# Transformer layer: cross-attention, chunked decay attention and mixture-of-experts feed-forward

A Trainium2 kernel in Tile, and a series of changes to it. Each change is traced through the code, then its result is given.

`phase_x` normalizes and transposes `x` into `hT`, quantizes it, and `queries` writes normalized queries to `qxD` in DRAM. A loop over 64 (batch, group) pairs then runs as a software pipeline: `stage_k` makes keys on the tensor engine, `stage_v` and `stage_b` their scales, `stage_s` the softmax and DMA transposes into `pT`, and `stage_o` the output for two groups. `load`, `load_n` and `load_q` bring in the next batch, and slices of the generator `attend` (self-attention) are woven in from the `todo` list. Tile derives the waits between tile accesses; tiles of one tag take its slots in code order, and a tag of `wk`, `cx` or `po` without its own `bufs` has two slots. Later phases do the projection, the decay attention and the expert layer.

## The inputs

The reference program's inputs, by name, type and shape:

~~~text
x: float32 [8, 64, 512]
ctx_2048: float32 [8, 1601, 512]
L0_xattn_ln_w: float32 [512]
L0_xattn_ln_b: float32 [512]
L0_xattn_wq: float32 [2048, 512]
L0_xattn_wq_scale: float32 []
L0_xattn_q_in_scale: float32 [512]
L0_xattn_wqx: float32 [2048, 512]
L0_xattn_wqx_scale: float32 []
L0_xattn_qx_in_scale: float32 [512]
L0_xattn_wk: float32 [1024, 512]
L0_xattn_wk_scale: float32 []
L0_xattn_k_in_scale: float32 [512]
L0_xattn_wv: float32 [1024, 512]
L0_xattn_wv_scale: float32 []
L0_xattn_v_in_scale: float32 [512]
L0_xattn_w_kv_x: float32 [2048, 512]
L0_xattn_qln_w: float32 [128]
L0_xattn_qln_b: float32 [128]
L0_xattn_kln_w: float32 [128]
L0_xattn_kln_b: float32 [128]
L0_xattn_qxln_w: float32 [128]
L0_xattn_qxln_b: float32 [128]
L0_xattn_kxln_w: float32 [128]
L0_xattn_kxln_b: float32 [128]
L0_xattn_wproj: float32 [512, 4096]
L0_xattn_proj_w_scale: float32 []
L0_xattn_proj_in_scale: float32 []
L0_xattn_proj_smooth: float32 [4096]
L0_attn_w_qkv: float32 [512, 8192]
L0_attn_w_z: float32 [512, 4096]
L0_attn_w_b: float32 [512, 32]
L0_attn_w_a: float32 [512, 32]
L0_attn_conv_w: float32 [8192, 4]
L0_attn_dt_bias: float32 [32]
L0_attn_a_log: float32 [32]
L0_attn_norm_w: float32 [128]
L0_attn_w_out: float32 [4096, 512]
L0_ffn_gate_w: float32 [8, 512]
L0_ffn_w1: float32 [8, 1024, 512]
L0_ffn_w2: float32 [8, 512, 1024]
L0_ffn_w3: float32 [8, 1024, 512]
~~~

## The kernel

This version passes the check below. Parts that the changes do not touch are left out, as marked.

~~~python
import math
from contextlib import ExitStack
import concourse.bass as bass
import concourse.tile as tile
from concourse import mybir
from concourse.masks import make_identity
F32 = mybir.dt.float32
F16 = mybir.dt.float16
BF = mybir.dt.bfloat16
U16 = mybir.dt.uint16
AF = mybir.ActivationFunctionType
ALU = mybir.AluOpType
AX = mybir.AxisListType
PSUM = bass.MemoryType.PSUM
DRAM = bass.MemoryType.DRAM
B, S, H, G, D, SC = 8, 64, 512, 8, 128, 1601
NTOK = B * S
TCH = [(t, min(128, SC - t)) for t in range(0, SC, 128)]
NT = len(TCH)
KBLK = [(0, 404), (404, 404), (808, 404), (1212, 389)]
SCP = NT * 128
ISQ = 1.0 / math.sqrt(D)
WS = 64.0
PSC = 1024.0
class Kern:
    CAP = 192
    def __init__(self, nc, tc, I, out, dbg=None):
        self.nc, self.tc, self.I, self.out, self.dbg = nc, tc, I, out, dbg or {}
        self.uid = 0
    def t(self, pool, shape, dt, tag, bufs=None):
        self.uid += 1
        kw = {} if bufs is None else {"bufs": bufs}
        return pool.tile(shape, dt, tag=tag, name=f"{tag}_{self.uid}", **kw)
    def dump(self, name, ap, where=None):
        if name in self.dbg:
            d = self.dbg[name]
            self.nc.sync.dma_start(d if where is None else d[where], ap)
    def rsqrt(self, pool, src, shape, tag):
        o = self.t(pool, shape, F32, tag)
        n = 1
        for s in shape[1:]:
            n *= s
        if len(shape) == 2:
            e = self.mhalf[: shape[0], :n]
        else:
            e = self.mhalf[: shape[0], :n].rearrange("p (a b) -> p a b", a=shape[1])
        self.nc.gpsimd.tensor_tensor(o, src, e, ALU.pow)
        return o
    def consts(self, pool):
        nc = self.nc
        self.ident = self.t(pool, [128, 128], F32, "ident")
        make_identity(nc, self.ident)
        self.mhalf = self.t(pool, [128, 64], F32, "mhalf")
        nc.gpsimd.memset(self.mhalf, -0.5)
        self.ones = self.t(pool, [128, 1], F16, "ones16")
        nc.gpsimd.memset(self.ones, 1.0)
    def col(self, pool, name, n, tag):
        t = self.t(pool, [128, n], F32, tag)
        self.nc.scalar.dma_start(t, self.I[name])
        return t
    def bc(self, pool, name, n, tag):
        t = self.t(pool, [128, n], F32, tag)
        self.nc.scalar.dma_start(t, self.I[name].broadcast_to([128, n]))
        return t
    def layer_stats(self, sp, x, n, eps, tag, bias_scale=1.0):
        nc = self.nc
        st = self.t(sp, [128, n, 6], F32, tag + "st")
        mv = self.t(sp, [128, n, 2], F32, tag + "mv")
        for c in range(n):
            nc.vector.bn_stats(st[:, c, :], x[:, c, :])
        for c in range(n):
            nc.vector.bn_aggr(mv[:, c, :], st[:, c, :])
        ve = self.t(sp, [128, n], F32, tag + "ve")
        nc.vector.tensor_scalar(ve, mv[:, :, 1], 1.0, eps, ALU.mult, ALU.add)
        rs = self.rsqrt(sp, ve, [128, n], tag + "rs")
        return mv, rs
    def normalize(self, out, x, mv, rs, n):
        for c in range(n):
            self.nc.vector.tensor_scalar(
                out[:, c, :], x[:, c, :], mv[:, c, 0:1], rs[:, c : c + 1], ALU.subtract, ALU.mult
            )
    def fp8(self, pool, y, out, shape, tag):
        nc = self.nc
        nc.vector.tensor_scalar(y, y, -448.0, None, ALU.max)
        e = self.t(pool, shape, BF, tag + "e", bufs=1)
        nc.vector.tensor_scalar(e.bitcast(U16), y.bitcast(U16), 0x7F80, None, ALU.bitwise_and)
        m = self.t(pool, shape, F32, tag + "m", bufs=1)
        nc.vector.tensor_scalar(m, e, 2.0**-6, 1.5 * 2.0**20, ALU.max, ALU.mult)
        s = self.t(pool, shape, F32, tag + "s", bufs=1)
        nc.vector.tensor_tensor(s, y, m, ALU.add)
        nc.gpsimd.tensor_tensor(out, s, m, ALU.subtract)
    def phase_x(self):
        nc, tc, I = self.nc, self.tc, self.I
        GP = 2
        f2 = lambda x: x.rearrange("p a b -> p (a b)")
        with ExitStack() as c:
            P = lambda n, b, **k: c.enter_context(tc.tile_pool(name=n, bufs=b, **k))
# ... lines 98 to 103 left out
            wsc = {n: self.bc(one, f"L0_xattn_w{n}_scale", 1, "wsc" + n) for n in names}
            lnw = {n: self.col(one, f"L0_xattn_{n}ln_w", 1, "lnw" + n) for n in ("qx", "q", "k", "kx")}
            lnb = {n: self.col(one, f"L0_xattn_{n}ln_b", 1, "lnb" + n) for n in ("qx", "q", "k", "kx")}
            rsm = self.col(one, "L0_xattn_proj_smooth", 32, "rsm")
            nc.vector.reciprocal(rsm, rsm)
            nc.vector.tensor_scalar(rsm, rsm, 1.0 / (PSC * WS), None, ALU.mult)
            kw, kb = lnw["kx"], lnb["kx"]
            kb2 = [self.t(one, [128, 1], F16, f"kb{i}") for i in range(2)]
            nc.scalar.copy(kb2[0], kb)
            nc.vector.tensor_tensor(kb2[1], kb, kb2[0], ALU.subtract)
            def split_kv(j):
                for ic in range(4):
                    st = self.t(wk, [128, 8, 128], F32, "s")
                    nc.sync.dma_start(
                        f2(st), I["L0_xattn_w_kv_x"][ic * 128 : (ic + 1) * 128, j * 1024 : (j + 1) * 1024]
                    )
                    if j == 0:
                        m = self.t(sm, [128, 8], F32, "wm")
                        nc.vector.tensor_reduce(m, st, AX.X, ALU.add)
                        nc.vector.tensor_scalar(m, m, 1.0 / 128, None, ALU.mult)
                        nc.vector.tensor_tensor(st, st, m.unsqueeze(2).broadcast_to([128, 8, 128]), ALU.subtract)
                    hl = [self.t(wk, [128, 8, 128], F16, f"P{i}", bufs=1) for i in range(2)]
                    nc.scalar.activation(hl[0], st, AF.Copy, scale=WS)
                    nc.vector.scalar_tensor_tensor(out=hl[1], in0=st, scalar=WS, in1=hl[0], op0=ALU.mult, op1=ALU.subtract)
                    for i in range(2):
                        nc.sync.dma_start(self.kvD[j, :, :, i, ic, :].rearrange("g p d -> p g d"), hl[i])
            def load_kv(j, g):
                w = self.t(cx, [128, 2, 4, 128], F16, "wkx" if j == 0 else "wvx")
                nc.sync.dma_start(w, self.kvD[j, g])
                return w
            xc = [self.t(wk, [128, 2, 512], F32, f"pT{i}") for i in range(2)]
            for k in range(4):
                nc.sync.dma_start(xc[k // 2][:, k % 2, :], I["x"][k * 128 : (k + 1) * 128, :])
            for _ in range(2):
                for i in range(2):
                    mv, rs = self.layer_stats(sm, xc[i], 2, 1e-5, "la")
                    self.normalize(xc[i], xc[i], mv, rs, 2)
            hT = [self.t(wk, [128, 2, 512], F32, f"pT{i}") for i in range(2)]
            for ic in range(4):
                p = self.t(po, [128, 4, 128], F32, "po")
                for k in range(4):
                    nc.tensor.transpose(p[:, k, :], xc[k // 2][:, k % 2, ic * 128 : (ic + 1) * 128], self.ident)
                nc.scalar.activation(
                    hT[ic // 2][:, ic % 2, :], f2(p), AF.Identity, scale=lw[:, ic : ic + 1], bias=lb[:, ic : ic + 1]
                )
                nc.sync.dma_start(self.hTD[:, ic, :], hT[ic // 2][:, ic % 2, :])
            def quantize(name, src=None):
                rsc = self.t(sm, [128, 4], F32, "rsc")
                nc.vector.reciprocal(rsc, isc[name])
                xq = self.t(one, [128, 4, 512], F16, "xq" + name)
                for ic in range(4):
                    for o in (slice(0, 256), slice(256, 512)):
                        if src:
                            h = src[ic // 2][:, ic % 2, o]
                        else:
                            h = self.t(wk, [128, 256], F32, "sq32", bufs=1)
                            nc.sync.dma_start(h, self.hTD[:, ic, o])
                        y = self.t(wk, [128, 256], BF, "ybf", bufs=1)
                        nc.vector.tensor_scalar(y, h, rsc[:, ic : ic + 1], 448.0, ALU.mult, ALU.min)
                        self.fp8(wk, y, xq[:, ic, o], [128, 256], "fo")
                return xq
            def norm_heads(p, name, n, q):
                st, mv = self.t(sm, [128, 4, 6], F32, "lst"), self.t(sm, [128, 4, 2], F32, "lmv")
                for a in range(n):
                    nc.vector.bn_stats(st[:, a, :], p[:, a, :])
                for a in range(n):
                    nc.vector.bn_aggr(mv[:, a, :], st[:, a, :])
                ve, nm = self.t(sm, [128, 4], F32, "lve"), self.t(sm, [128, 4], F32, "lnm")
                for a, w in ((slice(0, n), wsc[name]),) if name != "qk" else ((slice(0, 2), wsc["q"]), (slice(2, 3), wsc["k"])):
                    nc.vector.tensor_scalar(ve[:, a], mv[:, a, 1], w, w, ALU.mult, ALU.mult)
                nc.vector.tensor_scalar(ve[:, :n], ve[:, :n], 1e-5, None, ALU.add)
                rs = self.rsqrt(sm, ve[:, :n], [128, n], "lrs")
                for a, w in ((slice(0, n), wsc[name]),) if name != "qk" else ((slice(0, 2), wsc["q"]), (slice(2, 3), wsc["k"])):
                    nc.vector.tensor_scalar(rs[:, a], rs[:, a], w, None, ALU.mult)
                nc.vector.scalar_tensor_tensor(out=nm[:, :n], in0=mv[:, :n, 0], scalar=-1.0, in1=rs, op0=ALU.mult, op1=ALU.mult)
                for a in range(n):
                    nc.scalar.activation(q[:, a, :], p[:, a, :], AF.Identity, scale=rs[:, a : a + 1], bias=nm[:, a : a + 1])
            def parts(w, l, wst, s):
                nc.scalar.activation(w, wst, AF.Identity, scale=s)
                nc.vector.scalar_tensor_tensor(out=l, in0=wst, scalar=s, in1=w, op0=ALU.mult, op1=ALU.subtract)
            def queries(ob, xq):
                W = [self.t(wk, [128, 4, 512], F16, f"w{i}", bufs=1) for i in range(2)]
                for o in (slice(0, 256), slice(256, 512)):
                    wst = self.t(wk, [128, 4, 256], F32, "wst", bufs=1)
                    nc.sync.dma_start(
                        wst, I["L0_xattn_wqx"][:, ob * 512 + o.start : ob * 512 + o.stop].rearrange("(c p) o -> p c o", p=128)
                    )
                    for ic in range(4):
                        parts(W[0][:, ic, o], W[1][:, ic, o], wst[:, ic, :], isc["qx"][:, ic : ic + 1])
                for k in range(4):
                    p = self.t(psc, [128, 4, 128], F32, "psc")
                    for ic in range(4):
                        for j in range(2):
                            nc.tensor.matmul(
                                f2(p), xq[:, ic, k * 128 : (k + 1) * 128], W[j][:, ic, :],
                                start=(ic == 0 and j == 0), stop=(ic == 3 and j == 1),
                            )
                    q = self.t(wk, [128, 4, 128], F32, "pT1")
                    norm_heads(p, "qx", 4, q)
                    p2 = self.t(po, [128, 4, 128], F32, "po")
                    for a in range(4):
                        nc.tensor.transpose(p2[:, a, :], q[:, a, :], self.ident)
                    n32 = self.t(wk, [128, 2, 4, 64], F32, "oT0")
                    nc.scalar.activation(
                        n32, p2.rearrange("p a (b s) -> p b a s", b=2), AF.Identity, scale=lnw["qx"], bias=lnb["qx"]
                    )
                    st = [self.t(wk, [128, 2, 4, 64], F16, f"sqk{i}", bufs=1) for i in range(2)]
                    nc.scalar.copy(st[0], n32)
                    nc.gpsimd.tensor_tensor(st[1], n32, st[0], ALU.subtract)
                    for i in range(2):
                        nc.sync.dma_start(
                            self.qxD[2 * k : 2 * k + 2, i, :, ob * 4 : ob * 4 + 4, :].rearrange("b d h s -> d b h s"), st[i]
                        )
            xq, GW = {}, {}
            def group_weights(g):
                W = [self.t(wk, [128, 4, 512], F16, f"w{i}", bufs=1) for i in range(2)]
                for n, o, m in (("q", 0, 256), ("k", 256, 128), ("v", 384, 128)):
                    wst = self.t(wk, [128, 4, 256], F32, "wst", bufs=1)
                    nc.sync.dma_start(
                        wst[:, :, :m], I[f"L0_xattn_w{n}"][:, g * m : (g + 1) * m].rearrange("(c p) o -> p c o", p=128)
                    )
                    for ic in range(4):
                        parts(W[0][:, ic, o : o + m], W[1][:, ic, o : o + m], wst[:, ic, :m], isc[n][:, ic : ic + 1])
                GW[g] = W
            vsc = self.t(one, [128, 1], F32, "vsc")
            nc.vector.tensor_scalar(vsc, wsc["v"], WS, None, ALU.mult)
            spT = [self.t(one, [128, 2, 128], F16, f"spT{i}") for i in range(2)]
            for i in range(2):
                nc.gpsimd.memset(spT[i], 0.0)
            def attend(g, k):
                W = GW[g]
                p = self.t(px, [128, 4, 128], F32, "px")
                for n, o, m in (("q", 0, 2), ("k", 2, 1), ("v", 3, 1)):
                    for ic in range(4):
                        for j in range(2):
                            nc.tensor.matmul(
                                f2(p[:, o : o + m, :]), xq[n][:, ic, k * 128 : (k + 1) * 128], W[j][:, ic, o * 128 : (o + m) * 128],
                                start=(ic == 0 and j == 0), stop=(ic == 3 and j == 1),
                            )
                v = [self.t(wk, [128, 128], F16, f"sv{i}", bufs=1) for i in range(2)]
                nc.scalar.activation(v[0], p[:, 3, :], AF.Identity, scale=vsc)
                nc.vector.scalar_tensor_tensor(out=v[1], in0=p[:, 3, :], scalar=vsc, in1=v[0], op0=ALU.mult, op1=ALU.subtract)
                q = self.t(wk, [128, 3, 128], F32, "sq32", bufs=1)
                norm_heads(p, "qk", 3, q)
                yield
                p = self.t(px, [128, 3, 128], F32, "px")
                for a in range(3):
                    nc.tensor.transpose(p[:, a, :], q[:, a, :], self.ident)
# ... lines 252 to 274 left out
                )
                p = self.t(px, [128, 128], F32, "px")
                nc.tensor.transpose(p, f2(e), self.ident)
                for b2 in range(2):
                    r = slice(b2 * 64, b2 * 64 + 64)
                    self.split(spT[0][r, b2, :], spT[1][r, b2, :], p[r])
                p = self.t(px, [128, 2, 128], F32, "px")
                self.mm3(p, v, spT)
                yield
                self.quant_out(wk, p, 2, rsm[:, 2 * g : 2 * g + 2], 2 * k, 2 * g)
                yield
            cT, cN, qx = {}, {}, {}
            def load(b):
                hs, ls = [], []
                for ic in range(4):
                    h, l = self.t(cx, [128, SC], F16, "cTh", bufs=5), self.t(cx, [128, SC], F16, "cTl", bufs=5)
                    for t0, tn in ((0, 401), (401, 400), (801, 400), (1201, 400)):
                        st = self.t(cx, [128, 512], F32, "cst")[:, :tn]
                        ts = slice(t0, t0 + tn)
                        nc.sync.dma_start(st, I["ctxT"][b, ic * 128 : (ic + 1) * 128, ts])
                        nc.scalar.copy(h[:, ts], st)
                        nc.gpsimd.tensor_tensor(l[:, ts], st, h[:, ts], ALU.subtract)
                    hs.append(h)
                    ls.append(l)
                cT[b] = (hs, ls)
            def load_n(b):
                hs, ls = [], []
                for t0, tn in TCH:
                    st = self.t(cx, [128, 512], F32, "cst")
                    nc.sync.dma_start(st[:tn], I["ctx"][b, t0 : t0 + tn, :])
                    h, l = self.t(cx, [128, 512], F16, "cNh", bufs=14), self.t(cx, [128, 512], F16, "cNl", bufs=14)
                    nc.scalar.copy(h[:tn], st[:tn])
                    nc.gpsimd.tensor_tensor(l[:tn], st[:tn], h[:tn], ALU.subtract)
                    hs.append(h)
                    ls.append(l)
                cN[b] = (hs, ls)
            def load_q(b):
                qx[b] = self.t(cx, [128, 2, 16, 64], F16, "qx", bufs=1)
                nc.sync.dma_start(qx[b], self.qxD[b].rearrange("i d h s -> d i h s"))
            st = {}
            def stage_k(n):
                b, g = divmod(n, G)
                kh, kl = self.t(wk, [128, SC], F16, "kh", bufs=3), self.t(wk, [128, SC], F16, "kl", bufs=3)
                sqh, sql = self.t(wk, [128, SCP], F16, "sqh", bufs=1), self.t(wk, [128, SCP], F16, "sql", bufs=1)
                nc.gpsimd.memset(sqh[:, SC:], 0.0)
                nc.gpsimd.memset(sql[:, SC:], 0.0)
                w = load_kv(0, g)
                for t0, tn in KBLK:
                    p = self.t(pk, [128, 512], F32, "pk")[:, :tn]
                    ts = slice(t0, t0 + tn)
                    for ic in range(4):
                        self.mm3(p, [w[:, i, ic, :] for i in range(2)], [z[ic][:, ts] for z in cT[b]], ic == 0, ic == 3)
                    nc.scalar.activation(kh[:, ts], p, AF.Identity, scale=kw)
                    sq = self.t(wk, [128, 404], F32, "sq")[:, :tn]
                    nc.scalar.activation(sq, p, AF.Square, scale=1.0 / 16)
                    nc.vector.scalar_tensor_tensor(
                        out=kl[:, ts], in0=p, scalar=kw, in1=kh[:, ts], op0=ALU.mult, op1=ALU.subtract
                    )
                    nc.gpsimd.tensor_scalar(sqh[:, ts], sq, 1.0, 0.0, ALU.mult, ALU.add)
                    nc.gpsimd.tensor_tensor(sql[:, ts], sq, sqh[:, ts], ALU.subtract)
                st[n] = dict(kh=kh, kl=kl, sqh=sqh, sql=sql)
            def stage_v(n):
                b, g = divmod(n, G)
                z = st[n]
                p = self.t(pv, [128, 16], F32, "pv")
                for j in range(NT):
                    for i, q in enumerate((z["sqh"], z["sql"])):
                        nc.tensor.matmul(p[:, j : j + 1], q[:, j * 128 : j * 128 + 128], self.ones, start=i == 0, stop=i == 1)
                q2 = qx[b][:, :, 2 * g : 2 * g + 2, :].rearrange("p i h s -> p i (h s)")
                for i, (a, x) in enumerate(((0, 0), (0, 1), (1, 0))):
                    nc.tensor.matmul(p[:, 15:16], q2[:, a, :], kb2[x], start=i == 0, stop=i == 2)
                ve = self.t(sm, [128, NT], F32, "ve")
                nc.vector.tensor_scalar(ve, p[:, :NT], 256.0 / 128, 1e-5 * WS * WS, ALU.mult, ALU.add)
                z["cq"] = self.t(sm, [128, 1], F32, "cq1")
                nc.vector.tensor_scalar(z["cq"], p[:, 15:16], 1.0, None, ALU.mult)
                z["r"] = self.rsqrt(sm, ve, [128, NT], "vr")
            def stage_b(n):
                z = st[n]
                p = self.t(pv, [NT, 128], F32, "pv")
                nc.tensor.transpose(p, z["r"], self.ident)
                rr = self.t(sm, [NT, 128], F32, "rr")
                nc.vector.tensor_copy(rr, p)
                nc.sync.dma_start(self.rsD[n].rearrange("o (j p) -> (o j) p", j=NT), rr)
                rb = self.t(wk, [128, SCP], F32, "rb", bufs=1)
                nc.sync.dma_start(rb, self.rsD[n].broadcast_to([128, SCP]))
                z["rb"] = rb
            def stage_s(n):
                b, g = divmod(n, G)
                z = st[n]
                q2 = qx[b][:, :, 2 * g : 2 * g + 2, :].rearrange("p i h s -> p i (h s)")
                s = self.t(wk, [128, SC], F32, "s")
                mx = self.t(sm, [128, 4], F32, "mx")
                for k, (t0, tn) in enumerate(KBLK):
                    p = self.t(psc, [128, 512], F32, "psc")[:, :tn]
                    ts = slice(t0, t0 + tn)
                    for i, (a, x) in enumerate(((0, "kh"), (0, "kl"), (1, "kh"))):
                        nc.tensor.matmul(p, q2[:, a, :], z[x][:, ts], start=i == 0, stop=i == 2)
                    nc.vector.tensor_tensor_reduce(
                        out=s[:, ts], in0=p, in1=z["rb"][:, ts], scale=1.0, scalar=-3e38, op0=ALU.mult, op1=ALU.max,
                        accum_out=mx[:, k : k + 1],
                    )
                m = self.t(sm, [128, 1], F32, "m")
                nc.vector.tensor_reduce(m, mx, AX.X, ALU.max)
                nc.vector.tensor_tensor(m, m, z["cq"], ALU.add)
                nb = self.t(sm, [128, 1], F32, "nb")
                nc.vector.tensor_scalar(nb, m, z["cq"], -ISQ, ALU.subtract, ALU.mult)
                su = self.t(sm, [128, 1], F32, "su")
                nc.scalar.activation(s, s, AF.Exp, bias=nb, scale=ISQ, accum_out=su)
                nc.vector.reciprocal(su, su)
                nc.vector.tensor_scalar(su, su, PSC, None, ALU.mult)
                P2 = [self.t(wk, [128, SCP], F16, f"P{i}", bufs=1) for i in range(2)]
                for x in P2:
                    nc.gpsimd.memset(x[:, SC:], 0.0)
                nc.vector.tensor_scalar(P2[0][:, :SC], s, su, None, ALU.mult)
                nc.vector.scalar_tensor_tensor(
                    out=P2[1][:, :SC], in0=s, scalar=su, in1=P2[0][:, :SC], op0=ALU.mult, op1=ALU.subtract
                )
                gi = n % GP
                if gi == 0:
                    pT[n // GP] = [self.t(wk, [128, NT, GP, 128], F16, f"pT{i}") for i in range(2)]
                for i in range(2):
                    nc.sync.dma_start_transpose(pT[n // GP][i][:, :, gi, :], P2[i])
                del st[n]
            pT = {}
            def stage_o(j):
                b, g0 = divmod(j * GP, G)
                d = pT.pop(j)
                oT = [self.t(wk, [128, 4, GP, 128], F16, f"oT{i}") for i in range(2)]
                w = [load_kv(1, g0 + gi) for gi in range(GP)]
                for ic in range(4):
                    p = self.t(po, [128, GP, 128], F32, "po")
                    cs = slice(ic * 128, ic * 128 + 128)
                    for k, (t0, tn) in enumerate(TCH):
                        self.mm3(p, [z[k][:tn, cs] for z in cN[b]], [z[:tn, k] for z in d], k == 0, k == NT - 1)
                    nc.scalar.copy(oT[0][:, ic], p)
                    nc.vector.tensor_tensor(oT[1][:, ic], p, oT[0][:, ic], ALU.subtract)
                p = self.t(po, [128, GP, 128], F32, "po")
                for gi in range(GP):
                    for ic in range(4):
                        self.mm3(p[:, gi, :], [w[gi][:, i, ic, :] for i in range(2)], [z[:, ic, gi, :] for z in oT], ic == 0, ic == 3)
                self.quant_out(wk, p, 2 * GP, rsm[:, 16 + 2 * g0 : 16 + 2 * g0 + 2 * GP], b, 16 + 2 * g0)
            split_kv(0)
            load(0)
            xqx = quantize("qx", hT)
            for ob in range(4):
                queries(ob, xqx)
            NN = B * G
            items = [(g, k) for g in range(G) for k in range(4)]
            todo = []
            for g, k in items:
                todo.append((g, k))
            gen = None
            nsteps, total = 0, 4 * len(items)
            for n in range(NN + 5):
                if n < NN:
                    stage_k(n)
                if n == 0:
                    load_n(0)
                    split_kv(1)
                if n - 1 in range(0, NN, G):
                    load_q((n - 1) // G)
                if 0 <= n - 1 < NN:
                    stage_v(n - 1)
                if n % G == 2 and n // G + 1 < B:
                    load(n // G + 1)
                    load_n(n // G + 1)
                if 0 <= n - 2 < NN:
                    stage_s(n - 2)
                if n >= 4 and (n - 4) % GP == GP - 1:
                    stage_o((n - 4) // GP)
                if 0 <= n - 1 < NN:
                    stage_b(n - 1)
                if n == 3:
                    for m in ("q", "k", "v"):
                        xq[m] = quantize(m)
                while n >= 4 and nsteps < total and nsteps < (n - 3) * total / 55:
                    if gen is None:
                        g, k = todo.pop(0)
                        if k == 0:
                            group_weights(g)
                        gen = attend(g, k)
                    next(gen, None)
                    nsteps += 1
                    if nsteps % 4 == 0:
                        next(gen, None)
                        gen = None
    def quant_out(self, pool, po, nh, rsm, b, h0):
        nc = self.nc
        y32 = self.t(pool, [128, 4, 64], F32, "y32", bufs=1)
        pv = po.rearrange("p a (h s) -> p a h s", s=64)
        r = rsm.unsqueeze(1).broadcast_to([128, 2, 2]) if nh == 2 else rsm.rearrange("p (a h) -> p a h", a=2)
        nc.vector.tensor_tensor(
            y32.rearrange("p (a h) s -> p a h s", a=2), pv, r.unsqueeze(3).broadcast_to([128, 2, 2, 64]), ALU.mult
        )
        y = self.t(pool, [128, 4, 64], BF, "ybf", bufs=1)
        nc.vector.tensor_scalar(y, y32, 448.0, None, ALU.min)
        cq = self.t(pool, [128, 4, 64], F16, "cq")
        self.fp8(pool, y, cq, [128, 4, 64], "fo")
        if nh == 2:
            self.nc.sync.dma_start(self.cqD[:, b : b + 2, h0 : h0 + 2, :], cq.rearrange("p (b h) s -> p b h s", b=2))
        else:
            nc.sync.dma_start(self.cqD[:, b, h0 : h0 + nh, :], cq)
    def wblock(self, pool, src, scale, tag="wb", tagw=None, stb=1):
        nc = self.nc
        st = self.t(pool, [128, 4, 512], F32, tag + "s", bufs=stb)
        nc.sync.dma_start(st, src.rearrange("(c p) o -> p c o", p=128))
        tagw = tagw or tag
        h, l = self.t(pool, [128, 4, 512], F16, tagw + "h"), self.t(pool, [128, 4, 512], F16, tagw + "l")
        nc.scalar.activation(h, st, AF.Copy if isinstance(scale, float) else AF.Identity, scale=scale)
        nc.vector.scalar_tensor_tensor(out=l, in0=st, scalar=scale, in1=h, op0=ALU.mult, op1=ALU.subtract)
        return h, l
    def split(self, hi, lo, src, scale=1.0, eng=None):
        nc = self.nc
        if scale == 1.0:
            nc.scalar.copy(hi, src)
            (eng or nc.vector).tensor_tensor(lo, src, hi, ALU.subtract)
        else:
            nc.scalar.activation(hi, src, AF.Copy, scale=scale)
            (eng or nc.vector).scalar_tensor_tensor(out=lo, in0=src, scalar=scale, in1=hi, op0=ALU.mult, op1=ALU.subtract)
    def mm3(self, p, A, Bm, first=True, last=True):
        for n, (a, b) in enumerate(((0, 0), (0, 1), (1, 0))):
            self.nc.tensor.matmul(p, A[a], Bm[b], start=first and n == 0, stop=last and n == 2)
    def ln_T(self, sm, one, pt, x, tag, keep=None, htag=None):
        mv, rs = self.layer_stats(sm, x, 4, 1e-5, tag)
        h = self.t(one, [128, 4, 512], F32, htag or tag + "h", bufs=1)
        self.normalize(h, x, mv, rs, 4)
        hT = [self.t(keep or one, [128, 4, 512], F16, f"{tag}T{i}") for i in range(2)]
        for ic in range(4):
            p = self.t(pt, [128, 4, 128], F32, "pt")
            for k in range(4):
                self.nc.tensor.transpose(p[:, k, :], h[:, k, ic * 128 : (ic + 1) * 128], self.ident)
            self.split(hT[0][:, ic, :], hT[1][:, ic, :], p.rearrange("p a b -> p (a b)"))
        return hT
    def phase_proj(self, x1):
        nc, I = self.nc, self.I
        with ExitStack() as c:
            P = lambda n, b, **k: c.enter_context(self.tc.tile_pool(name=n, bufs=b, **k))
# ... lines 512 to 523 left out
            for blk in range(8):
                W = self.wblock(w, I["L0_xattn_wproj"][blk * 512 : (blk + 1) * 512, :], 1.0)
# ... lines 526 to 538 left out
    def phase_g(self, x1):
        nc, tc, I = self.nc, self.tc, self.I
        CK, CQ, CV, CT = 256.0, 4096.0, 64.0, 64.0
        CM = CQ / CK
        CR = 16.0
        CO = 64.0
        f2 = lambda x: x.rearrange("p a b -> p (a b)")
        with ExitStack() as c:
            P = lambda n, b, **k: c.enter_context(tc.tile_pool(name=n, bufs=b, **k))
# ... lines 548 to 636 left out
            def a_kq(q):
                z = G4[q]
                z["kq"] = [self.t(wk, [128, 4, 2, 512], F16, f"kq{i}", bufs=1) for i in range(2)]
                for y, (kind, cs) in enumerate((("k", CK), ("q", CQ))):
                    W = W0
                    if q + y > 0:
                        W = self.wblock(w, I["L0_attn_w_qkv"][:, (4 - 4 * y + q) * 512 : (5 - 4 * y + q) * 512], WS)
# ... lines 644 to 671 left out
            def a_v(q):
                z = G4[q]
                z["vb"] = []
                for hb in range(2):
                    W = self.wblock(w, I["L0_attn_w_qkv"][:, (8 + 2 * q + hb) * 512 : (9 + 2 * q + hb) * 512], WS)
# ... lines 677 to 686 left out
            def a_z(q):
                for hb in range(2):
                    W = self.wblock(w, I["L0_attn_w_z"][:, (2 * q + hb) * 512 : (2 * q + hb + 1) * 512], WS)
                    for k in range(4):
                        p = self.t(pl, [128, 512], F32, "pl")
                        for ic in range(4):
                            self.mm3(p, [h[:, ic, k * 128 : k * 128 + 128] for h in hT], [x[:, ic, :] for x in W], ic == 0, ic == 3)
                        gz = self.t(wk, [128, 512], F32, "gz")
                        nc.scalar.activation(gz, p, AF.Silu, scale=1.0 / WS)
                        nc.sync.dma_start(self.gzD[k, :, (2 * q + hb) * 512 : (2 * q + hb + 1) * 512], gz)
                        yield
# ... lines 698 to 710 left out
            def decay2(q):
                z = G4[q]
                for k in range(4):
                    d = z["dc"][:, k]
                    nc.gpsimd.tensor_tensor(
                        d, d, z["br"][:, k].rearrange("p h v -> p (h v)").unsqueeze(2).broadcast_to([128, 8, 64]), ALU.mult
                    )
            def stage_b(q, k):
                z = G4[q]
                kq = z["kq"]
                p = self.t(pb, [128, 4, 2, 64], F32, "pb")
                for kh in range(4):
                    for b2 in range(2):
                        ts = slice((2 * k + b2) * 64, (2 * k + b2) * 64 + 64)
                        self.mm3(p[b2 * 64 : b2 * 64 + 64, kh], [x[:, kh, 0, ts] for x in kq], [x[:, kh, :, ts] for x in kq])
                d = z["dc"][:, k].rearrange("p (h v) i -> p h v i", v=2)
                S32, M32 = self.t(wk, [128, 8, 64], F32, "S32"), self.t(wk, [128, 8, 64], F32, "M32")
                for y, x in enumerate((S32, M32)):
                    nc.vector.tensor_tensor(
                        x.rearrange("p (h v) i -> p h v i", v=2), p[:, :, y, :].unsqueeze(2).broadcast_to([128, 4, 2, 64]), d, ALU.mult
                    )
                for b2 in range(2):
                    for x in range(2):
                        r0 = b2 * 64 + x * 32
                        n = k * 4 + b2 * 2 + x
                        nc.sync.dma_start(
                            self.sD[q, n * 8 : n * 8 + 8].rearrange("h a i -> a h i"), S32[r0 : r0 + 32, :, x * 32 : x * 32 + 32]
                        )
                S2 = z["S", k] = self.t(wk, [128, 2, 8, 64], F16, "S2", bufs=5)
                M2 = z["M", k] = self.t(wk, [128, 2, 8, 64], F16, "M2", bufs=5)
                self.split(S2[:, 0], S2[:, 1], S32, CT)
                self.split(M2[:, 0], M2[:, 1], M32, 1.0, nc.gpsimd)
                if q == 1 and k == 1:
                    self.dump("S32", S32)
                    self.dump("M32", M32)
            def stage_c(q):
                SM = self.t(wk, [128, 32, 32], F32, "SM", bufs=1)
                nc.sync.dma_start(SM, self.sD[q])
                eng = nc.gpsimd
                X = self.t(wk, [128, 32, 32], F32, "X", bufs=1)
# ... lines 751 to 769 left out
            def stage_d(q, k):
                z = G4[q]
                n = q * 4 + k
                T, R = Tt[n % 2], Rb[n % 2]
                S2, M2 = z["S", k], z["M", k]
                U = self.t(wk, [128, 2, 8, 32], F16, "U")
# ... lines 776 to 864 left out
            def w_out(q):
                G4[q]["wo"] = [
                    self.wblock(w, I["L0_attn_w_out"][(2 * q + i) * 512 : (2 * q + i + 1) * 512, :], nw, "wb", tagw="wo")
                    for i in range(2)
                ]
# ... lines 870 to 883 left out
            def steps(gen, n):
                return [lambda: next(gen, None)] * n
            def pipe(q):
                gens = [stage_d(q, k) for k in range(4)]
                out = []
                lag = 1 if q == 3 else 2
                for s in range(5 + lag * 3):
                    for k in range(4):
                        if 0 <= s - lag * k < 5:
                            out.append(lambda g=gens[k]: next(g, None))
                return out
# ... lines 895 to 916 left out
    def phase_m(self, x2):
        nc, tc, I = self.nc, self.tc, self.I
        E, CAP, FAR = 8, self.CAP, 10000
        CT = [(t, min(128, CAP - t)) for t in range(0, CAP, 128)]
        with ExitStack() as c:
            P = lambda n, b, **k: c.enter_context(tc.tile_pool(name=n, bufs=b, **k))
# ... lines 923 to 936 left out
    def experts(self, c, x2, keep, hT, ov, cnt, CAP, CT, FAR):
        nc, tc, I = self.nc, self.tc, self.I
        E = 8
        f2 = lambda x: x.rearrange("p a b -> p (a b)")
        P = lambda n, b, **k: c.enter_context(tc.tile_pool(name=n, bufs=b, **k))
        one, sm, w, wk = P("mone", 1), P("msm", 2), P("mw", 3), P("mwk", 2)
        pa, py, pt = P("mpa", 2, space=PSUM), P("mpy", 2, space=PSUM), P("mpt", 2, space=PSUM)
        def weights(e):
            r = {}
            for n in ("w1", "w3"):
                r[n] = [self.wblock(w, I["L0_ffn_" + n][e, :, fb * 512 : (fb + 1) * 512], WS, "wb", n, 3) for fb in range(2)]
            r["w2"] = [self.wblock(w, I["L0_ffn_w2"][e, fb * 512 : (fb + 1) * 512, :], WS, "wb", "w2", 3) for fb in range(2)]
            return r
        W = {0: weights(0)}
# ... lines 951 to 1027 left out
        OT = self.t(one, [128, E, 8, 128], F16, "OT")
        Y = [self.t(one, [128, E, len(CT), 512], F16, f"Y{i}") for i in range(2)]
        def gather(e):
            O = self.t(wk, [128, 4, 256], F16, "O")
# ... lines 1032 to 1093 left out
    def dense(self, c, x2, hT, ov):
        nc, tc, I = self.nc, self.tc, self.I
        P = lambda n, b, **k: c.enter_context(tc.tile_pool(name=n, bufs=b, **k))
# ... lines 1097 to 1099 left out
        for e in range(8):
            hh = [self.t(wk, [128, 8, 512], F16, f"hh{i}") for i in range(2)]
            for fb in range(2):
                W1 = self.wblock(w, I["L0_ffn_w1"][e, :, fb * 512 : (fb + 1) * 512], WS, "wa")
                W3 = self.wblock(w, I["L0_ffn_w3"][e, :, fb * 512 : (fb + 1) * 512], WS, "wc")
                for j in range(4):
                    js = slice(j * 128, j * 128 + 128)
                    pp = []
                    for n, W in ((0, W1), (1, W3)):
                        p = self.t(pa, [128, 512], F32, f"pa{n}")
                        for ic in range(4):
                            self.mm3(p, [x[:, ic, js] for x in W], [h[:, ic, :] for h in hT], ic == 0, ic == 3)
                        pp.append(p)
                    s32 = self.t(wk, [128, 512], F32, "s32")
                    nc.scalar.activation(s32, pp[0], AF.Silu, scale=1.0 / WS)
                    nc.vector.tensor_tensor(s32, s32, pp[1], ALU.mult)
                    self.split(hh[0][:, fb * 4 + j, :], hh[1][:, fb * 4 + j, :], s32)
            W2 = [self.wblock(w, I["L0_ffn_w2"][e, fb * 512 : (fb + 1) * 512, :], WS, "wd") for fb in range(2)]
            for k in range(4):
                p = self.t(py, [128, 512], F32, "py")
                for f in range(8):
                    self.mm3(
                        p, [x[:, f, k * 128 : k * 128 + 128] for x in hh], [x[:, f % 4, :] for x in W2[f // 4]], f == 0, f == 7
                    )
                nc.vector.scalar_tensor_tensor(
                    out=x2[:, k, :], in0=p, scalar=ov[:, k, e : e + 1], in1=x2[:, k, :], op0=ALU.mult, op1=ALU.add
                )
def build(nc, tc, I, out, dbg=None, phases="x0 x1 pj gd mo"):
    k = Kern(nc, tc, I, out, dbg)
    with ExitStack() as c:
        top = c.enter_context(tc.tile_pool(name="const", bufs=1))
        dr = c.enter_context(tc.tile_pool(name="dram", bufs=1, space=DRAM))
        k.consts(top)
        k.qxD = k.t(dr, [8, 2, 128, 16, 64], F16, "qxD")
        k.cqD = k.t(dr, [128, 8, 32, 64], F16, "cqD")
        k.kvD = k.t(dr, [2, G, 128, 2, 4, 128], F16, "kvD")
        k.hTD = k.t(dr, [128, 4, 512], F32, "hTD")
        k.rsD = k.t(dr, [B * G, 1, SCP], F32, "rsD")
        k.grD = k.t(dr, [4, 2, 1, 4, 8, 64], F32, "grD")
        k.gzD = k.t(dr, [4, 128, 4096], F32, "gzD")
        k.sD = k.t(dr, [4, 128, 32, 32], F32, "sD")
        k.xD = k.t(dr, [4, 2, 16, 2, 8, 1024], F16, "xD")
        if "x1" in phases:
            k.phase_x()
        if "qxD" in k.dbg:
            nc.sync.dma_start(k.dbg["qxD"], k.qxD)
            nc.sync.dma_start(k.dbg["cqD"], k.cqD if "x1" in phases else k.cqD[:, :, :16, :])
        res = c.enter_context(tc.tile_pool(name="res", bufs=1))
        x1 = k.t(res, [128, 4, 512], F32, "x1")
# ... lines 1149 to 1156 left out
def layout(inp):
# ... lines 1158 to 1163 left out
    X = "L0_xattn_"
    for n in ("ln_w", "ln_b"):
        r[X + n] = a[X + n].reshape(4, 128).T
    for n in ("q", "qx", "k", "v"):
        r[f"{X}w{n}"] = a[f"{X}w{n}"].T
        r[f"{X}w{n}_scale"] = a[f"{X}w{n}_scale"].reshape(1, 1)
# ... lines 1170 to 1178 left out
    A = "L0_attn_"
# ... lines 1180 to 1189 left out
def kernel(**inputs):
# ... lines 1191 to 1195 left out
    I = {
        n: nc.dram_tensor(f"in_{n}", a.shape, mybir.dt.from_np(a.dtype), kind="ExternalInput").ap()
        for n, a in arrays.items()
    }
    out = nc.dram_tensor("out", (NTOK, H), F32, kind="ExternalOutput").ap()
# ... lines 1201 to 1205 left out
~~~

## The check

Each version is built for the chip and then run in the instruction-level simulator with its race detector on. The run must end, and the outputs must be finite and agree with the reference within bounds. A version can fail by a data race (a PSUM bank conflict among them), a semaphore race, a deadlock, NaN or inf, wrong values, a read of memory that it has not written, or a refusal by the build. The simulator fills memory that was never written with NaN and refuses most reads of bytes that still belong to an earlier tile. Tile gives a tile its slot at its first write; tiles of one tag take their slots in the order in which the code first writes them, while other ready work may be reordered; a deadlock over slots is found when the kernel is built.

## Change 1, to the kernel above

~~~diff
--- before.py
+++ after.py
@@ -134,10 +134,15 @@
             xc = [self.t(wk, [128, 2, 512], F32, f"pT{i}") for i in range(2)]
             for k in range(4):
                 nc.sync.dma_start(xc[k // 2][:, k % 2, :], I["x"][k * 128 : (k + 1) * 128, :])
-            for _ in range(2):
-                for i in range(2):
-                    mv, rs = self.layer_stats(sm, xc[i], 2, 1e-5, "la")
-                    self.normalize(xc[i], xc[i], mv, rs, 2)
+            for i in range(2):
+                mv, rs = self.layer_stats(sm, xc[i], 2, 1e-5, "la")
+                v2 = self.t(sm, [128, 2], F32, "lav")
+                nc.vector.tensor_tensor(v2, rs, rs, ALU.mult)
+                nc.vector.tensor_tensor(v2, v2, mv[:, :, 1], ALU.mult)
+                nc.vector.tensor_scalar(v2, v2, 1e-5, None, ALU.add)
+                r2 = self.rsqrt(sm, v2, [128, 2], "lar")
+                nc.vector.tensor_tensor(r2, r2, rs, ALU.mult)
+                self.normalize(xc[i], xc[i], mv, r2, 2)
             hT = [self.t(wk, [128, 2, 512], F32, f"pT{i}") for i in range(2)]
             for ic in range(4):
                 p = self.t(po, [128, 4, 128], F32, "po")
@@ -182,7 +187,7 @@
                 nc.scalar.activation(w, wst, AF.Identity, scale=s)
                 nc.vector.scalar_tensor_tensor(out=l, in0=wst, scalar=s, in1=w, op0=ALU.mult, op1=ALU.subtract)
             def queries(ob, xq):
-                W = [self.t(wk, [128, 4, 512], F16, f"w{i}", bufs=1) for i in range(2)]
+                W = [self.t(wk, [128, 4, 512], F16, *(("pT0",) if ob % 2 else (f"w{i}", 1))) for i in range(2)]
                 for o in (slice(0, 256), slice(256, 512)):
                     wst = self.t(wk, [128, 4, 256], F32, "wst", bufs=1)
                     nc.sync.dma_start(
@@ -304,7 +309,7 @@
                     nc.sync.dma_start(st[:tn], I["ctx"][b, t0 : t0 + tn, :])
                     h, l = self.t(cx, [128, 512], F16, "cNh", bufs=14), self.t(cx, [128, 512], F16, "cNl", bufs=14)
                     nc.scalar.copy(h[:tn], st[:tn])
-                    nc.gpsimd.tensor_tensor(l[:tn], st[:tn], h[:tn], ALU.subtract)
+                    (nc.vector if b == 0 else nc.gpsimd).tensor_tensor(l[:tn], st[:tn], h[:tn], ALU.subtract)
                     hs.append(h)
                     ls.append(l)
                 cN[b] = (hs, ls)
@@ -336,17 +341,12 @@
             def stage_v(n):
                 b, g = divmod(n, G)
                 z = st[n]
-                p = self.t(pv, [128, 16], F32, "pv")
+                p = self.t(pv, [128, NT], F32, "pv")
                 for j in range(NT):
                     for i, q in enumerate((z["sqh"], z["sql"])):
                         nc.tensor.matmul(p[:, j : j + 1], q[:, j * 128 : j * 128 + 128], self.ones, start=i == 0, stop=i == 1)
-                q2 = qx[b][:, :, 2 * g : 2 * g + 2, :].rearrange("p i h s -> p i (h s)")
-                for i, (a, x) in enumerate(((0, 0), (0, 1), (1, 0))):
-                    nc.tensor.matmul(p[:, 15:16], q2[:, a, :], kb2[x], start=i == 0, stop=i == 2)
                 ve = self.t(sm, [128, NT], F32, "ve")
-                nc.vector.tensor_scalar(ve, p[:, :NT], 256.0 / 128, 1e-5 * WS * WS, ALU.mult, ALU.add)
-                z["cq"] = self.t(sm, [128, 1], F32, "cq1")
-                nc.vector.tensor_scalar(z["cq"], p[:, 15:16], 1.0, None, ALU.mult)
+                nc.vector.tensor_scalar(ve, p, 256.0 / 128, 1e-5 * WS * WS, ALU.mult, ALU.add)
                 z["r"] = self.rsqrt(sm, ve, [128, NT], "vr")
             def stage_b(n):
                 z = st[n]
@@ -362,6 +362,10 @@
                 b, g = divmod(n, G)
                 z = st[n]
                 q2 = qx[b][:, :, 2 * g : 2 * g + 2, :].rearrange("p i h s -> p i (h s)")
+                p = self.t(pv, [128, 1], F32, "pv")
+                self.mm3(p, [q2[:, i, :] for i in range(2)], kb2)
+                cq = self.t(sm, [128, 1], F32, "cq1")
+                nc.vector.tensor_copy(cq, p)
                 s = self.t(wk, [128, SC], F32, "s")
                 mx = self.t(sm, [128, 4], F32, "mx")
                 for k, (t0, tn) in enumerate(KBLK):
@@ -375,9 +379,9 @@
                     )
                 m = self.t(sm, [128, 1], F32, "m")
                 nc.vector.tensor_reduce(m, mx, AX.X, ALU.max)
-                nc.vector.tensor_tensor(m, m, z["cq"], ALU.add)
+                nc.vector.tensor_tensor(m, m, cq, ALU.add)
                 nb = self.t(sm, [128, 1], F32, "nb")
-                nc.vector.tensor_scalar(nb, m, z["cq"], -ISQ, ALU.subtract, ALU.mult)
+                nc.vector.tensor_scalar(nb, m, cq, -ISQ, ALU.subtract, ALU.mult)
                 su = self.t(sm, [128, 1], F32, "su")
                 nc.scalar.activation(s, s, AF.Exp, bias=nb, scale=ISQ, accum_out=su)
                 nc.vector.reciprocal(su, su)
@@ -431,13 +435,13 @@
                 if n == 0:
                     load_n(0)
                     split_kv(1)
-                if n - 1 in range(0, NN, G):
-                    load_q((n - 1) // G)
                 if 0 <= n - 1 < NN:
                     stage_v(n - 1)
                 if n % G == 2 and n // G + 1 < B:
                     load(n // G + 1)
                     load_n(n // G + 1)
+                if n - 2 in range(0, NN, G):
+                    load_q((n - 2) // G)
                 if 0 <= n - 2 < NN:
                     stage_s(n - 2)
                 if n >= 4 and (n - 4) % GP == GP - 1:
~~~

The change folds two normalizations into one, puts odd-ob weights of queries in pT0, moves the kb2 product into stage_s, delays load_q, and uses the vector engine in load_n(0). Two things are to be checked: whether pT0 can hold both W tiles of an odd ob once hT[0] is read, and whether qx[b] is loaded before its first reader and its single slot is released in time.

`pT0` has two slots, taken in the order `xc[0]`, `hT[0]`, the two `W` tiles of ob 1, the two of ob 3, then `pT[0]`. `xc[0]` ends with the transposes. `hT[0]` ends with its DMAs to `hTD` and `quantize("qx", hT)`, before `queries`; the calls at n == 3 read `hTD` through `sq32`. So ob 1 gets both slots, each sized for a 6656-byte `pT` tile against 4096 for `W`. Ob 3 waits for the matmuls of ob 1, whose outputs go through `psc`, `pT1` and `po` and never need `pT0`.

`stage_v` no longer reads `qx`. The first reader of `qx[b]` is `stage_s(8b)` at n = 8b + 2, and `load_q(b)` stands before it in that iteration. The last reader of `qx[b - 1]` is `stage_s(8b - 1)` at n = 8b + 1, so the single slot is released by earlier code.

`mm3` forms the same three products with `kb2`. `r2` is the product of the two former scales, as the second mean was zero, and the vector engine does the same subtraction.

Verdict: it passes the check.

Result: the version passed the check.

## Change 2, to the kernel above

~~~diff
--- before.py
+++ after.py
@@ -153,13 +153,10 @@
                 xq = self.t(one, [128, 4, 512], F16, "xq" + name)
                 for ic in range(4):
                     for o in (slice(0, 256), slice(256, 512)):
-                        if src:
-                            h = src[ic // 2][:, ic % 2, o]
-                        else:
-                            h = self.t(wk, [128, 256], F32, "sq32", bufs=1)
-                            nc.sync.dma_start(h, self.hTD[:, ic, o])
                         y = self.t(wk, [128, 256], BF, "ybf", bufs=1)
-                        nc.vector.tensor_scalar(y, h, rsc[:, ic : ic + 1], 448.0, ALU.mult, ALU.min)
+                        nc.vector.tensor_scalar(
+                            y, hT[ic // 2][:, ic % 2, o], rsc[:, ic : ic + 1], 448.0, ALU.mult, ALU.min
+                        )
                         self.fp8(wk, y, xq[:, ic, o], [128, 256], "fo")
                 return xq
             def norm_heads(p, name, n, q):
~~~

The change makes every quantize call read the hT tiles in SBUF instead of staging hTD through sq32, with the calls for q, k and v still at n == 3. Two things are to be checked: whether queries can pass all its q tiles through pT1 while hT[1] stays live, and whether the quantize reads can finish without waiting on stage_s writes that need the pT0 and pT1 slots of hT.

`pT1` has two slots. `hT[1]` holds one, and the 16 `q` tiles (4 `ob`, 4 `k` each) use the other, which `xc[1]` gives up after the transposes. A `q` is written by `norm_heads`, read by four transposes into `p2` and then released. None of these steps waits for the slot of `hT[1]`, so `queries` ends with that tile intact.

`stage_s(0)` at n = 2 writes `pT[0]` into the second slot of each tag, left by `xc[0]` in `pT0` and by the last `q` in `pT1`. The next pair, `pT[1]`, is first written by `stage_s(2)` at n = 4, behind the three calls at n == 3.

Those calls read `hT` and `rsc` and write `ybf`, `foe`, `fom`, `fos` and `xq` tiles. The earlier holders of the shared tags belong to `quantize("qx", hT)`, and `quant_out` comes later in the code. No read of `hT` therefore waits for a loop stage, and `pT[1]` gets its slots once `hT` is released. The values are the rows that `hTD` held.

Verdict: it passes the check.

Result: the version passed the check.

## Change 3, on top of change 2

~~~diff
--- before.py
+++ after.py
@@ -152,11 +152,12 @@
                 nc.vector.reciprocal(rsc, isc[name])
                 xq = self.t(one, [128, 4, 512], F16, "xq" + name)
                 for ic in range(4):
+                    h = src[ic // 2][:, ic % 2, :] if src else self.t(cx, [128, 512], F32, "cst")
+                    if not src:
+                        nc.sync.dma_start(h, self.hTD[:, ic, :])
                     for o in (slice(0, 256), slice(256, 512)):
                         y = self.t(wk, [128, 256], BF, "ybf", bufs=1)
-                        nc.vector.tensor_scalar(
-                            y, hT[ic // 2][:, ic % 2, o], rsc[:, ic : ic + 1], 448.0, ALU.mult, ALU.min
-                        )
+                        nc.vector.tensor_scalar(y, h[:, o], rsc[:, ic : ic + 1], 448.0, ALU.mult, ALU.min)
                         self.fp8(wk, y, xq[:, ic, o], [128, 256], "fo")
                 return xq
             def norm_heads(p, name, n, q):
@@ -415,6 +416,8 @@
             xqx = quantize("qx", hT)
             for ob in range(4):
                 queries(ob, xqx)
+            split_kv(1)
+            load_n(0)
             NN = B * G
             items = [(g, k) for g in range(G) for k in range(4)]
             todo = []
@@ -425,9 +428,6 @@
             for n in range(NN + 5):
                 if n < NN:
                     stage_k(n)
-                if n == 0:
-                    load_n(0)
-                    split_kv(1)
                 if n - 1 in range(0, NN, G):
                     load_q((n - 1) // G)
                 if 0 <= n - 1 < NN:
~~~

The change has quantize load hTD by rows into cst tiles when no src is given, and moves split_kv(1) and load_n(0) from iteration 0 to before the loop. Two things are to be checked: whether the cst tiles of quantize get slots after load(1) and load_n(1) without waiting on work that needs quantize first, and whether kvD and cN[0] are complete before stage_o reads them.

At n = 2 `load_n(1)` asks for 13 `cst`, `cNh` and `cNl` tiles. `cN[0]` holds 13 of the 14 slots until its last readers, the matmuls of `stage_o(3)` at n = 11. So `load_n(1)` finishes one tile pair, and its next two `cst` tiles keep both slots. The `cst` of `quantize("q")` at n == 3 comes behind them in tag order and waits for `stage_o(3)`.

`ybf` has one slot, and the `y` tiles of `quantize` precede that of `quant_out` in `stage_o(0)`, at n = 5. That `y` cannot be written, so the single `y32` of `stage_o(0)` is not released. The last `p` of `stage_o(1)` and of `stage_o(2)` then cannot be read and occupy both `po` slots, and the first `p` of `stage_o(3)` gets none. The circle closes: `quantize`, `cst`, `cNh`, `stage_o(3)`, `po`, `y32`, `ybf`, `quantize`. `attend` lacks `xq` as well, so `group_weights(1)` waits for `w0` with its `wst` tile held.

`kvD` and `cN[0]` are written before the loop, ahead of every `stage_o`; that place holds.

Verdict: it deadlocks.

Result: the version deadlocked.

~~~text
DeadlockException: Deadlock detected!
Tile wst_1095_4743 (needed by I-4744, InstDMACopy from kernel.py::220) is waiting for a slot of tag 'wst' of pool 'xwk' (bufs=1); all of that tag's slots are held by wst_1094_4733.
Tile w0_1092_4731 (needed by I-4735, InstActivation from kernel.py::180) is waiting for a slot of tag 'w0' of pool 'xwk' (bufs=1); all of that tag's slots are held by w0_686_2498.
Tile cNh_457_1773 (needed by I-1775, InstTensorCopy from kernel.py::304) is waiting for a slot of tag 'cNh' of pool 'xcx' (bufs=14); all of that tag's slots are held by cNh_340_1284, cNh_343_1290, cNh_346_1296, cNh_349_1302, cNh_352_1308, cNh_355_1314, cNh_358_1320, cNh_361_1326, cNh_364_1332, cNh_367_1338, cNh_370_1344, cNh_373_1350, cNh_376_1356, cNh_454_1767.
[cut]
~~~
